# A change to a kernel

A Trainium2 kernel in raw Bass. Each change is traced through the code before it is run; then its result is given, and at the end why.

## The inputs

The reference program's inputs, by name, type and shape:

~~~text
L0_attn_x: float32 [4, 2048, 256]
L0_attn_c_attn_w: float32 [768, 256]
L0_attn_c_attn_b: float32 [768]
L0_attn_q2l_w: float32 [32, 16]
L0_attn_q2l_b: float32 [32]
L0_attn_kv2l_w: float32 [32, 16]
L0_attn_kv2l_b: float32 [32]
L0_attn_l2o_w: float32 [16, 32]
L0_attn_l2o_b: float32 [16]
L0_attn_wqk_w: float32 [32, 32]
L0_attn_wqk_b: float32 [32]
L0_attn_cproj_w: float32 [256, 256]
L0_attn_cproj_b: float32 [256]
L0_ffn_rw1: float32 [256, 1024]
L0_ffn_rb1: float32 [1024]
L0_ffn_rw2: float32 [1024, 8]
L0_ffn_rb2: float32 [8]
L0_ffn_ew1: float32 [8, 256, 1024]
L0_ffn_eb1: float32 [8, 1024]
L0_ffn_ew2: float32 [8, 1024, 256]
L0_ffn_eb2: float32 [8, 256]
~~~

## The kernel

This version passes the check below. Parts that the changes do not touch are left out, as marked.

~~~python
from contextlib import ExitStack
import numpy as np
import concourse.bass as bass
from concourse import mybir
F32 = mybir.dt.float32
F32R = mybir.dt.float32r
BF16 = mybir.dt.bfloat16
U32 = mybir.dt.uint32
ALU = mybir.AluOpType
ACT = mybir.ActivationFunctionType
AX = mybir.AxisListType
P = 128
B, T, C = 4, 2048, 256
N = B * T
H, HD, L = 16, 16, 32
HG = P // L
G = H // HG
CH = 512
NC = T // CH
TT = CH // P
KC = C // P
SLOTS = B * G
SCALE = float(L) ** -0.5
E, CAP, HID = 8, 1024, 1024
MC = HID // P
NEG = -1.0e30
FREE = 1
class Scope:
    def __init__(self, nc, ctx, stage):
        self.nc, self.ctx, self.stage = nc, ctx, stage
    def sb(self, name, shape, dt=F32):
        return self.ctx.enter_context(self.nc.sbuf_tensor(f"{self.stage}_{name}", shape, dt))
    def ps(self, name, shape, dt=F32):
        return self.ctx.enter_context(self.nc.psum_tensor(f"{self.stage}_{name}_bank", shape, dt))
    def sem(self, name):
        return self.ctx.enter_context(self.nc.semaphore(f"{self.stage}_{name}"))
def project_heads(nc, a, d):
# ... lines 38 to 40 left out
    with ExitStack() as ctx:
        s = Scope(nc, ctx, "proj")
        sb, ps, sem = s.sb, s.ps, s.sem
# ... lines 44 to 106 left out
        for free in (q_done, k_full_done, *parts_out, *v_out):
            nc.sync.sem_inc(free, FREE)
        for free, buffers in ((fin_q_ready, OPS), (fin_k_ready, OPS), (parts_done, 2), (k_high_done, 2), (v_copied, 2)):
            nc.sync.sem_inc(free, buffers)
        block = ctx.enter_context(nc.Block())
# ... lines 112 to 124 left out
        def units(c, per, plus=0, bufs=1):
            return c[0] * (NU // bufs * per) + (c[1] // bufs * per + plus)
        def chunks(c, per, plus=0, bufs=1):
# ... lines 128 to 141 left out
            def load(chunk, buf):
                pool.dma_start(xt[:, buf], xt_src[chunk]).then_inc(xt_in[buf], 16)
# ... lines 144 to 284 left out
        def _(dve):
# ... lines 286 to 330 left out
            def values(c):
                buf = c[1] // G % 2
                for pair in range(2):
                    dve.wait_ge(v_ready, chunks(c, 2, pair + 1))
                    dve.wait_ge(v_out[buf], chunks(c, 16 * G, FREE, bufs=2))
                    for t in range(2):
                        last = nc.vector.tensor_tensor(
# ... lines 338 to 354 left out
KS = [(p, c, kt) for p in range(2) for c in range(NC) for kt in range(TT * (c + 1))]
# ... lines 356 to 368 left out
def attend(nc, a, d):
    ITS = SLOTS // 2
    NK = len(KS)
    with ExitStack() as ctx:
        s = Scope(nc, ctx, "att")
        sb, ps, sem = s.sb, s.ps, s.sem
# ... lines 375 to 381 left out
        ident = sb("ident", [P, P])
# ... lines 383 to 413 left out
        for free in (y_done, max_split, *y_out):
            nc.sync.sem_inc(free, FREE)
        block = ctx.enter_context(nc.Block())
# ... lines 417 to 419 left out
        MISC_HEAD = 2
# ... lines 421 to 447 left out
        def load(sp, slot, par, c):
            for dst, f in ((q_st[0:L, c], 0), (q_st[L:2 * L, c], 0), (q_st[2 * L:3 * L, c], 1),
                           (k_st[0:L, par, c], 2), (k_st[L:2 * L, par, c], 3), (k_st[2 * L:3 * L, par, c], 2)):
                sp.dma_start(dst.bitcast(F32), qk_src[slot, c, f]).then_inc(loaded[c], 16)
            sp.dma_start(v_st[:, par, c], d["v"][slot, c]).then_inc(loaded[c], 16)
# ... lines 453 to 586 left out
        def _(act):
            def read_acc(it, n):
                act.wait_ge(weighted, it * NK + last_step(n))
                act.wait_ge(y_done, it * (2 * NC) + (max(n - 1, 0) + FREE))
                nc.scalar.activation(y_raw[:, n % 2], acc[:], ACT.Copy).then_inc(acc_read, 1)
            with act.Fori(0, ITS) as it:
                for k in range(NK):
                    p, c, kt = KS[k]
                    q0 = max(kt - TT * c, 0) * P
                    if k >= 4:
                        act.wait_ge(weighted, it * NK + (k - 3))
                    for j in range(HG):
                        act.wait_ge(scored, it * (HG * NK) + (HG * k + j + 1))
                        nc.scalar.activation(probs[:, k % 4, j, q0:CH], score_ps[(HG * k + j) % 3][:, q0:CH],
                                             ACT.Exp).then_inc(exped, 1)
                    if k and first_of_chunk(k):
                        read_acc(it, chunk_step(k) - 1)
                read_acc(it, 2 * NC - 1)
        @block.gpsimd
        def _(pool):
            nc.gpsimd.memset(k_st[3 * L:3 * L + 2].bitcast(F32), 1.0).then_inc(ones_set, 1)
            zero = pool.to_reg(0.0)
            with pool.Fori(0, ITS) as it:
                for k in range(NK):
                    p, c, kt = KS[k]
                    if kt < TT * c:
                        continue
                    q0 = (kt - TT * c) * P
                    pool.wait_ge(exped, it * (HG * NK) + HG * (k + 1))
                    pool.sem_inc(edge_due, 1)
                    edge = probs[:, k % 4, :, q0:q0 + P]
                    nc.gpsimd.affine_select(out=edge, in_=edge, pattern=[[0, HG], [1, P]], compare_op=ALU.is_ge,
                                            fill=zero, base=0, channel_multiplier=-1).then_inc(masked, 1)
        @block.vector
        def _(dve):
# ... lines 622 to 674 left out
                    use += 1
                divide(it, 2 * NC - 1, MISC_HEAD + use)
# ... lines 677 to 687 stand in the diff
        l2o = sb("l2o", [P, 64])
        kv2l = sb("kv2l", [P, 64])
# ... lines 690 to 699 left out
        ident = sb("ident", [P, P])
        fold8 = sb("fold8", [P, E])
        before_f = sb("before_f", [P, P])
        before = sb("before", [P, P], BF16)
        ones_b = sb("ones_b", [P, P], BF16)
        rev = sb("rev", [P, E])
        head_map = sb("head_map", [64, 64])
        bias_col = sb("bias_col", [64, P])
        ones = sb("ones", [64, P])
# ... lines 709 to 721 stand in the diff
        rstd = sb("rstd", [P, SUBS, TT])
        shift = sb("shift", [P, SUBS, TT])
# ... lines 724 to 729 left out
        top = sb("top", [P, 2, TT])
        cand = sb("cand", [P, 2, TT, E])
        rank = sb("rank", [P, 2, TT])
        hot = sb("hot", [P, 2, TT, E])
        hot_b = sb("hot_b", [P, SUBS, TT, E], BF16)
        seen = sb("seen", [P, E])
        seen_add = sb("seen_add", [P, E])
        seen_b = sb("seen_b", [P, SUBS, E], BF16)
        at_pos = sb("at_pos", [P, 2, TT, E])
        pos = sb("pos", [P, 2 * TT])
# ... lines 740 to 746 stand in the diff
        hid_ps = [ps(f"hid{i}", [P, CH]) for i in range(2)]
        l2_ps = ps("l2", [P, CH])
        small = ps("small", [P, 2, TT, E])
        fold_in = sem("fold_in")
# ... lines 751 to 756 stand in the diff
        mixed = sem("mixed")
        z_done = sem("z_done")
        stats_done = sem("stats_done")
        moments_done = sem("moments_done")
        aggr_due = sem("aggr_due")
        std_done = sem("std_done")
        rstd_done = sem("rstd_done")
        norm_ready = sem("norm_ready")
# ... lines 765 to 769 left out
        turned_copied = sem("turned_copied")
        x1t_split = sem("x1t_split")
        hid_ready = sem("hid_ready")
        hid_done = sem("hid_done")
# ... lines 774 to 780 left out
        slots_done = sem("slots_done")
# ... lines 782 to 784 left out
        x1_out = [sem(f"x1_out{i}") for i in range(ROUND)]
        for free in (z_done, turned_copied, l2_copied, pos_read, *x1_out, hid_ready, logits_ready, x1_done,
                     hid_done, mixed, x1t_split):
            nc.sync.sem_inc(free, FREE)
        nc.sync.sem_inc(rows_free, ROUND)
        block = ctx.enter_context(nc.Block())
        loads = [
            (l2o[:], a["l2o"]), (kv2l[:], a["kv2l"]), (kv2l_b[:], a["kv2l_b"]), (l2o_b[:], a["l2o_b"]),
# ... lines 793 to 805 stand in the diff
            body, r = c
            return body * (ROUND // bufs * per) + (r // bufs * per + plus)
# ... lines 808 to 814 left out
        def is_first(c):
# ... lines 816 to 819 left out
        def _(sp):
            def load(chunk, buf):
                sp.dma_start(yr[:, buf], d["y"].rearrange("b c p t n -> (b c) p t n")[chunk]).then_inc(chunk_in[buf], 16)
                sp.dma_start(xr[:, buf], x_src[chunk]).then_inc(chunk_in[buf], 16)
# ... lines 824 to 839 stand in the diff
            store((0, 0), 0)
            early.load_first(sp)
            def step(c):
                chunk = {k: c[0] * ROUND + (c[1] + k) for k in (1, 3)}
                if not isinstance(c[0], int):
                    chunk = {k: sp.snap(v) for k, v in chunk.items()}
# ... lines 846 to 851 left out
                if not is_first(c):
                    done = after(c, -1)
                    sp.wait_ge(scattered[done[1] % ROUND], count(done, 16 * 2 * TT, 16 * 2 * TT, bufs=ROUND))
                    sp.sem_inc(rows_free, 1)
# ... lines 856 to 868 stand in the diff
            def bias(c):
                sub = c[1] % SUBS
                pool.wait_ge(chunk_in[sub], count(c, 32, 32, bufs=SUBS))
                if c[1] >= SUBS:
                    pool.wait_ge(z_done, count(c, 2, 2 - 2 * SUBS + FREE))
                nc.gpsimd.tensor_tensor(xb[:, sub], xr[:, sub], b_out[:].unsqueeze(1).broadcast_to([P, TT, C]),
                                        ALU.add).then_inc(biased, 1)
# ... lines 876 to 882 stand in the diff
                        x1[:, c[1] % ROUND, kt % TT, :], None, bounds_check=last_slot, oob_is_err=False,
                    ).then_inc(scattered[c[1] % ROUND], 16)
# ... lines 885 to 896 left out
        def _(pe):
# ... lines 898 to 902 left out
            for g in range(G):
                half = 64 * (g % 2)
# ... lines 905 to 988 left out
        def _(act):
# ... lines 990 to 992 left out
            def deviation(c):
                act.wait_ge(moments_done, count(c, TT, TT))
                nc.scalar.activation(std[:, c[1] % SUBS], moments[:, c[1] % SUBS, :, 1], ACT.Sqrt,
                                     bias=eps[:]).then_inc(std_done, 1)
            def norm(c, tiles):
                sub, buf = c[1] % SUBS, c[1] % ROUND
                act.wait_ge(norm_ready, count(c, 1, 1))
# ... lines 1000 to 1006 stand in the diff
                    act.wait_ge(y_turned, count(c, KC, k + 1))
                    if not is_first(c):
                        act.wait_ge(mixed, count(c, 2, FREE))
                    nc.scalar.activation(yt[:, k], xt_ps[k][:], ACT.Copy).then_inc(turned_copied, 1)
            def step(c):
                ahead = not is_last(c, 1)
# ... lines 1013 to 1030 left out
            deviation((0, 0))
            norm((0, 0), range(TT))
            run_steps(act, step)
# ... lines 1034 to 1039 stand in the diff
            nc.vector.tensor_copy(head_map[:], mix_ps[0][0:64, 0, 0:64]).then_inc(folded, 1)
            nc.vector.tensor_scalar(bias_col[:], ones[:], mix_ps[0][0:64, 0, 64:65], l2o_b[:], ALU.mult, ALU.add).then_inc(folded, 1)
            dve.wait_ge(folded, 4)
            nc.vector.tensor_copy(w_out[:], mix_ps[1][:]).then_inc(folded, 1)
            nc.vector.tensor_tensor(b_out[:], xt_ps[0][:, 0:C], cproj_b[:], ALU.add).then_inc(folded, 1)
            dve.wait_ge(consts_in, 16 * (len(loads) - FOLD_LOADS))
            nc.vector.tensor_copy(before[:], before_f[:]).then_inc(folded, 1)
# ... lines 1047 to 1053 left out
            def moments_of(c):
                sub = c[1] % SUBS
                for i in range(2):
                    dve.wait_ge(mixed, count(c, 2, i + 1 + FREE))
                    dve.wait_ge(biased, count(c, 1, 1))
                    if c[1] >= SUBS:
                        dve.wait_ge(x1_done, count(c, TT, TT - TT * SUBS + FREE))
                    nc.vector.tensor_tensor(z[:, sub, 2 * i:2 * i + 2], mix_ps[i][:], xb[:, sub, 2 * i:2 * i + 2],
                                            ALU.add).then_inc(z_done, 1)
                for t in range(TT):
                    if t % 2 == 0:
                        dve.wait_ge(z_done, count(c, 2, t // 2 + 1 + FREE))
                    nc.vector.bn_stats(stats[:, sub, t], z[:, sub, t]).then_inc(stats_done, 1)
                for t in range(TT):
                    dve.wait_ge(stats_done, count(c, TT, t + 1))
                    dve.sem_inc(aggr_due, 1)
                    nc.vector.bn_aggr(moments[:, sub, t], stats[:, sub, t]).then_inc(moments_done, 1)
                dve.wait_ge(std_done, count(c, 1, 1))
                nc.vector.reciprocal(rstd[:, sub], std[:, sub]).then_inc(rstd_done, 1)
# ... lines 1073 to 1079 stand in the diff
                    dve.wait_ge(step_done, count(c, STEPS, first + i + 1))
                return len(steps)
            rev_b = rev[:].unsqueeze(1).broadcast_to([P, TT, E])
            def wide(ap):
                return ap.unsqueeze(2).broadcast_to([P, TT, E])
            def choose(c):
                dve.wait_ge(logits_ready, count(c, 1, 1 + FREE))
                v = nc.vector
                sub, ci = c[1] % SUBS, c[0] * ROUND + c[1]
                n = chained(c, 0, [lambda: v.tensor_tensor(logits[:], small[:, 0], rb2[:], ALU.add)])
                for k, vals in enumerate((logits, rest)):
                    n += chained(c, n, [
# ... lines 1092 to 1094 left out
                        lambda: v.tensor_reduce(rank[:, k], cand[:, k], AX.X, ALU.max),
                        lambda: v.tensor_tensor(hot[:, k], wide(rank[:, k]), rev_b, ALU.is_equal),
                    ])
# ... lines 1098 to 1106 stand in the diff
                    lambda: v.tensor_reduce(seen_add[:], hot_b[:, sub].rearrange("p t e -> p e t"), AX.X, ALU.add),
                    lambda: v.tensor_tensor(seen[:], seen[:], seen_add[:], ALU.add)])
                return n
            def place(c, n):
                v = nc.vector
                sub, ci = c[1] % SUBS, c[0] * ROUND + c[1]
                for k in range(2):
                    dve.wait_ge(pos_ready, count(c, 1, 1))
                    last = v.tensor_tensor(at_pos[:, k], hot[:, k], small[:, 1], ALU.mult)
                last.then_inc(pos_read, 1)
                dve.wait_ge(pos_read, count(c, 1, 1 + FREE))
                flat = rank[:].rearrange("p k t -> p (k t)")
                n += chained(c, n, [
                    lambda: v.tensor_reduce(pos[:], at_pos[:].rearrange("p k t e -> p (k t) e"), AX.X, ALU.add),
                    lambda: v.tensor_scalar(fits[:], pos[:], float(CAP), None, ALU.is_lt),
# ... lines 1122 to 1132 stand in the diff
                if not is_first(c):
                    n = choose(after(c, -1))
# ... lines 1135 to 1140 left out
            place((0, NCH - 1), choose((0, NCH - 1)))
class ExpertOperands:
    def __init__(self, nc, ctx, a):
# ... lines 1144 to 1149 stand in the diff
        self.b2 = s.sb("b2", [P, SUBS, C])
        self.ident_in = s.sem("ident_in")
# ... lines 1152 to 1157 left out
    def load_biases(self, sp, e, sub):
        for dst, src in ((self.b1[:, sub], self.a["eb1"][e]), (self.b2[:, sub], self.a["eb2"][e])):
# ... lines 1160 to 1165 stand in the diff
def experts(nc, a, d, early):
    ITS = E // SUBS
    HALVES = SUBS * CAP // CH
# ... lines 1169 to 1177 stand in the diff
        w2_low = sb("w2_low", [P, SUBS, MC, C], F32R)
        rows_high = sb("rows_high", [P, 2, KC, CH], F32R)
        rows_low = sb("rows_low", [P, 2, KC, CH], F32R)
# ... lines 1181 to 1186 stand in the diff
        eo_ps = [ps(f"eo{i}", [P, 2, C]) for i in range(2)]
        rows_in = [sem(f"rows_in{i}") for i in range(HALVES)]
# ... lines 1189 to 1192 left out
        turned_copied = sem("turned_copied")
        hid_high_done = sem("hid_high_done")
        hid_ready = sem("hid_ready")
# ... lines 1196 to 1207 stand in the diff
            body(ITS - 1, True)
        @block.sync
        def _(sp):
            def load_rows(h, q):
                sp.dma_start(rows[:, q], rows_src[h]).then_inc(rows_in[q], 16)
            for q in range(HALVES):
                load_rows(q, q)
            def body(it, half, ahead, expert_ahead):
                for q in range(HALVES):
                    if ahead is not None and q % 2 == 0:
                        sp.wait_ge(weights_split, it * (2 * SUBS) + (q + 2))
# ... lines 1219 to 1239 stand in the diff
                    pe.wait_ge(turned_copied, it * (KC * HALVES) + ((KC * q + max(k - 1, 0) if q or k else 0) + FREE))
                    for t in range(TT):
                        last = nc.tensor.transpose(xt_ps[k][:, t * P:(t + 1) * P], rows[:, q % HALVES, t, k * P:(k + 1) * P], ident[:])
                    last.then_inc(turned, 1)
            def first(it, q):
# ... lines 1245 to 1257 left out
            def second(it, q):
# ... lines 1259 to 1269 left out
            def body(it, last):
                for q in range(HALVES):
                    first(it, q)
                    if not last or q + 1 < HALVES:
                        turn(it, q + 1)
                    second(it, q)
# ... lines 1276 to 1278 left out
        def _(act):
# ... lines 1280 to 1290 left out
            def body(it, last):
                for q in range(HALVES):
                    if q % 2 == 0:
                        act.wait_ge(b_in[q // 2], it * 32 + 32)
                    for m in range(MC):
                        act.wait_ge(hid_ready, it * (MC * HALVES) + (MC * q + m + 1 + FREE))
                        nc.scalar.activation(hid_high[:, m], hid_ps[m % 4][:], ACT.Relu, bias=b1[:, q // 2, m:m + 1])
# ... lines 1298 to 1303 stand in the diff
                        high_weights(it, q // 2 + 1)
            high_weights(0, 0)
# ... lines 1306 to 1308 left out
        def _(dve):
            def low_weights(it, sub):
                for i, (w, high, low) in enumerate(((w1, w1_high, w1_low), (w2, w2_high, w2_low))):
                    dve.wait_ge(weights_high, it * (2 * SUBS) + (2 * sub + i + 1))
                    nc.vector.tensor_tensor(low[:, sub % SUBS], w[:, sub % SUBS], high[:, sub % SUBS].bitcast(F32),
                                            ALU.subtract).then_inc(weights_split, 1)
            def rows_of(it, q):
                for k in range(KC):
# ... lines 1317 to 1332 stand in the diff
                                                ALU.subtract).then_inc(hid_done, 1)
                    if not last or q + 1 < HALVES:
# ... lines 1335 to 1472 stand in the diff
    angle = np.outer(np.arange(T, dtype=f), inv).astype(f)
    cos = np.tile(np.repeat(np.cos(angle), 2, axis=1).T, (HG, 1)).astype(f)
    sin = np.tile(np.repeat(np.sin(angle), 2, axis=1).T, (HG, 1)).astype(f)
# ... lines 1476 to 1478 left out
    rot[1, even + 1, even], rot[1, even, even + 1] = -1.0, 1.0
    row = np.arange(P)
# ... lines 1481 to 1486 stand in the diff
    }
def laid_out(w):
# ... lines 1489 to 1493 left out
    bias = w["L0_attn_c_attn_b"]
    return {
# ... lines 1496 to 1502 left out
        "b_v": np.tile(bias[2 * C:], (P, 1)),
        "b_small": np.stack([np.tile(w[f"L0_attn_{n}_b"], HG) for n in ("q2l", "kv2l", "wqk")], axis=1),
# ... lines 1505 to 1508 left out
        "kv2l_b": np.tile(w["L0_attn_kv2l_b"], HG)[:, None],
        "l2o_b": np.tile(w["L0_attn_l2o_b"], HG)[:, None],
        "cproj_t": w["L0_attn_cproj_w"].T,
        "cproj_b": np.tile(w["L0_attn_cproj_b"], (P, 1)),
        "rw1": w["L0_ffn_rw1"], "rw2": w["L0_ffn_rw2"],
        "rb1": w["L0_ffn_rb1"].reshape(MC, P).T,
        "rb2": np.tile(w["L0_ffn_rb2"], (P, TT, 1)),
        "ew1": w["L0_ffn_ew1"], "ew2": w["L0_ffn_ew2"],
        "eb1": w["L0_ffn_eb1"].reshape(E, MC, P).transpose(0, 2, 1),
        "eb2": np.tile(w["L0_ffn_eb2"][:, None, :], (1, P, 1)),
    }
def program(nc, a, out):
    def scratch(name, shape, dt=F32):
        return nc.dram_tensor(name, shape, dt, kind="Internal").ap()
    d = {
        "qk": scratch("qk_parts", (SLOTS + 1, NC, 4, P, CH)),
        "v": scratch("v_tokens", (SLOTS + 1, NC, P, TT, HG * L)),
# ... lines 1526 to 1546 stand in the diff
    nc = bacc.Bacc("TRN2", target_bir_lowering=False, num_devices=1)
    arrays = {**laid_out({k: np.asarray(v) for k, v in inputs.items()}), **const_arrays()}
# ... lines 1549 to 1555 left out
~~~

## The check

Each version is built for the chip and then run in the instruction-level simulator with its race detector on. The run must end, and the outputs must be finite and agree with the reference within bounds. A version can fail by a data race, a semaphore race, a deadlock, NaN or inf, wrong values, a read of memory that it has not written, or a refusal by the build. The simulator fills memory that was never written with NaN and refuses most reads of bytes that still belong to an earlier tile.

## Change 1, to the kernel above

~~~diff
--- before.py
+++ after.py
@@ -677,11 +677,13 @@
 EPS = 1e-5
 SUBS = 2
 DROPPED = 65536
-def mix_and_route(nc, a, d, keep_on_chip, early):
+TAGS = 3
+ROW = C + TAGS
+ROW_ID, FIRST, GAP = C, C + 1, C + 2
+def mix_and_route(nc, a, d, early):
     NCH = B * NC
     ROUND = 4
     BODIES = (NCH - 1) // ROUND
-    gather_idx, kept, top_vals = keep_on_chip
     with ExitStack() as ctx:
         s = Scope(nc, ctx, "mix")
         sb, ps, sem = s.sb, s.ps, s.sem
@@ -709,13 +711,15 @@
         w_out = sb("w_out", [P, KC, C])
         b_out = sb("b_out", [P, C])
         eps = sb("eps", [P, 1])
-        zero_rows = sb("zero_rows", [P, 2048])
+        empty_rows = sb("empty_rows", [P, 8, ROW])
+        empty_ids = sb("empty_ids", [P, 8])
+        row_ids = sb("row_ids", [P, B * NC, TT])
         yr = sb("yr", [P, SUBS, TT, C])
         yt = sb("yt", [P, KC, CH])
         xr = sb("xr", [P, SUBS, TT, C])
         xb = sb("xb", [P, SUBS, TT, C])
         z = sb("z", [P, SUBS, TT, C])
-        x1 = sb("x1", [P, ROUND, TT, C])
+        x1 = sb("x1", [P, ROUND, TT, ROW])
         stats = sb("stats", [P, SUBS, TT, 6])
         moments = sb("moments", [P, SUBS, TT, 2])
         std = sb("std", [P, SUBS, TT])
@@ -740,7 +744,6 @@
         fits = sb("fits", [P, 2 * TT])
         slot = sb("slot", [P, 2 * TT])
         off = sb("off", [P, 2 * TT])
-        clipped = sb("clipped", [P, 2 * TT])
         scatter_idx = sb("scatter_idx", [P, SUBS, 2 * TT], U32)
         mix_ps = [ps(f"mix{i}", [P, 2, C]) for i in range(2)]
         xt_ps = [ps(f"xt{i}", [P, CH]) for i in range(2)]
@@ -751,6 +754,8 @@
         consts_in = sem("consts_in")
         set_up = sem("set_up")
         folded = sem("folded")
+        ids_in = sem("ids_in")
+        empty_set = sem("empty_set")
         disp_zeroed = sem("disp_zeroed")
         chunk_in = [sem(f"chunk_in{i}") for i in range(SUBS)]
         biased = sem("biased")
@@ -793,13 +798,14 @@
             (cproj[:], a["cproj_t"].rearrange("(g r) n -> r g n", r=64)), (cproj_b[:], a["cproj_b"]),
             (rw1[:], a["rw1"].rearrange("(k p) n -> p k n", p=P)), (rb1[:], a["rb1"]),
             (rw2[:, :, 0:E], a["rw2"].rearrange("(m p) n -> p m n", p=P)), (rb2[:], a["rb2"]), (ident[:], a["ident"]),
-            (fold8[:], a["fold8"]), (before_f[:], a["before"]), (rev[:], a["rev"]),
+            (fold8[:], a["fold8"]), (before_f[:], a["before"]), (rev[:], a["rev"]), (row_ids[:], a["row_ids"]),
         ]
         FOLD_LOADS = 6
-        SET_UP = 7
+        SET_UP = 6
         FOLDED = 8
         disp_rows = d["disp"].rearrange("(i p r) c -> i p (r c)", p=P, r=8)
         x_src = a["x"].rearrange("(i t p) c -> i p t c", p=P, t=TT)
+        z_rows = d["z"][0:N].rearrange("(i p t) c -> i p t c", p=P, t=TT)
         def after(c, k):
             return c[0], c[1] + k
         def count(c, per, plus=0, bufs=1):
@@ -824,16 +830,18 @@
             def store(c, chunk):
                 sp.wait_ge(x1_done, count(c, TT, TT + FREE))
                 buf = c[1] % ROUND
-                sp.dma_start(d["x1"][chunk], x1[:, buf].rearrange("p t c -> p (t c)")).then_inc(x1_out[buf], 16)
+                sp.dma_start(z_rows[chunk], x1[:, buf, :, 0:C]).then_inc(x1_out[buf], 16)
             for dst, src in loads[:FOLD_LOADS]:
                 sp.dma_start(dst, src).then_inc(fold_in, 16)
+            sp.dma_start(empty_ids[:], a["empty_ids"]).then_inc(ids_in, 16)
             load(0, 0)
             for dst, src in loads[FOLD_LOADS:]:
                 sp.dma_start(dst, src).then_inc(consts_in, 16)
             load(1, 1)
-            sp.wait_ge(set_up, SET_UP)
+            sp.wait_ge(empty_set, 2)
             for i in range(E):
-                sp.dma_start(disp_rows[i], zero_rows[:]).then_inc(disp_zeroed, 16)
+                sp.dma_start(disp_rows[i], empty_rows[:].rearrange("p r c -> p (r c)")).then_inc(disp_zeroed, 16)
+            sp.dma_start(d["z"][N:N + P], empty_rows[:, 0, 0:C]).then_inc(disp_zeroed, 16)
             sp.wait_ge(y_turned, KC)
             sp.wait_ge(biased, 1)
             load(2, 0)
@@ -856,13 +864,14 @@
             run_steps(sp, step)
             for i in range(ROUND):
                 sp.wait_ge(x1_out[i], 16 * NCH // ROUND + FREE)
+            sp.wait_ge(disp_zeroed, 16 * (E + 1))
         @block.gpsimd
         def _(pool):
             pool.memset(eps[:], EPS).then_inc(set_up, 1)
             pool.memset(ones[:], 1.0).then_inc(set_up, 1)
             pool.memset(seen[:], 0.0).then_inc(set_up, 1)
             pool.memset(seen_b[:], 0.0).then_inc(set_up, 1)
-            pool.memset(zero_rows[:], 0.0).then_inc(set_up, 1)
+            pool.memset(empty_rows[:], 0.0).then_inc(empty_set, 1)
             pool.memset(ones_b[:], 1.0).then_inc(set_up, 1)
             pool.wait_ge(folded, FOLDED - 2)
             last_slot = pool.to_reg(E * CAP - 1)
@@ -876,7 +885,7 @@
             def scatter(c):
                 pool.wait_ge(slots_done, count(c, 1, 1))
                 pool.sem_inc(scatter_due, 1)
-                pool.wait_ge(disp_zeroed, 16 * E)
+                pool.wait_ge(disp_zeroed, 16 * (E + 1))
                 for kt in range(2 * TT):
                     pool.indirect_dma_start(
                         d["disp"], bass.IndirectOffsetOnAxis(ap=scatter_idx[:, c[1] % SUBS, kt:kt + 1], axis=0),
@@ -1000,7 +1009,7 @@
                 act.wait_ge(rows_free, count(c, 1, 1))
                 act.wait_ge(x1_out[buf], count(c, 16, FREE, bufs=ROUND))
                 for t in tiles:
-                    nc.scalar.activation(x1[:, buf, t], z[:, sub, t], ACT.Identity, bias=shift[:, sub, t:t + 1],
+                    nc.scalar.activation(x1[:, buf, t, 0:C], z[:, sub, t], ACT.Identity, bias=shift[:, sub, t:t + 1],
                                          scale=rstd[:, sub, t:t + 1]).then_inc(x1_done, 1)
             def copy_y(c):
                 for k in range(KC):
@@ -1034,6 +1043,9 @@
         @block.vector
         def _(dve):
             nc.vector.memset(rw2[:, :, E:L], 0.0).then_inc(set_up, 1)
+            dve.wait_ge(ids_in, 16)
+            dve.wait_ge(empty_set, 1)
+            nc.vector.tensor_copy(empty_rows[:, :, ROW_ID].bitcast(U32), empty_ids[:]).then_inc(empty_set, 1)
             dve.wait_ge(set_up, SET_UP)
             dve.wait_ge(fold_in, 16 * FOLD_LOADS)
             dve.wait_ge(folded, 1)
@@ -1073,7 +1085,7 @@
                 dve.wait_ge(rstd_done, count(c, 1, 1))
                 nc.vector.scalar_tensor_tensor(shift[:, sub], moments[:, sub, :, 0], -1.0, rstd[:, sub],
                                                ALU.mult, ALU.mult).then_inc(norm_ready, 1)
-            STEPS = 22
+            STEPS = 20
             def chained(c, first, steps):
                 for i, issue in enumerate(steps):
                     issue().then_inc(step_done, 1)
@@ -1098,9 +1110,7 @@
                     if k == 0:
                         n += chained(c, n, [
                             lambda: v.scalar_tensor_tensor(rest[:], hot[:, 0], -3.0e38, logits[:], ALU.mult, ALU.add)])
-                n += chained(c, n, [
-                    lambda: v.tensor_copy(seen_b[:, sub], seen[:]),
-                    lambda: v.tensor_copy(top_vals[:, ci], top[:].rearrange("p k t -> p (k t)"))])
+                n += chained(c, n, [lambda: v.tensor_copy(seen_b[:, sub], seen[:])])
                 nc.vector.tensor_tensor(hot_b[:, sub], hot[:, 0], hot[:, 1], ALU.add).then_inc(hot_done, 1)
                 dve.wait_ge(hot_done, count(c, 1, 1))
                 n += chained(c, n, [
@@ -1122,11 +1132,11 @@
                     lambda: v.tensor_scalar(off[:], fits[:], -float(DROPPED), float(DROPPED + E * CAP), ALU.mult, ALU.add),
                     lambda: v.scalar_tensor_tensor(slot[:], flat, -float(CAP), pos[:], ALU.mult, ALU.add)])
                 dve.wait_ge(rows_free, count(c, 1, ROUND - 1))
-                n += chained(c, n, [
-                    lambda: v.tensor_tensor(scatter_idx[:, sub], slot[:], off[:], ALU.add),
-                    lambda: v.tensor_scalar(clipped[:], pos[:], float(CAP - 1), float(E * CAP), ALU.min, ALU.add)])
-                v.tensor_copy(kept[:, ci], fits[:])
-                v.scalar_tensor_tensor(gather_idx[:, ci], flat, -float(CAP), clipped[:], ALU.mult, ALU.add).then_inc(slots_done, 1)
+                n += chained(c, n, [lambda: v.tensor_tensor(scatter_idx[:, sub], slot[:], off[:], ALU.add)])
+                tags = x1[:, c[1] % ROUND]
+                v.tensor_copy(tags[:, :, ROW_ID].bitcast(U32), row_ids[:, ci])
+                v.tensor_copy(tags[:, :, FIRST], rank[:, 0])
+                v.tensor_tensor(tags[:, :, GAP], top[:, 1], top[:, 0], ALU.subtract).then_inc(slots_done, 1)
                 assert n == STEPS, n
             def step(c):
                 split_x1(c)
@@ -1144,6 +1154,7 @@
         s = Scope(nc, ctx, "exp")
         self.a = a
         self.ident = s.sb("ident", [P, P])
+        self.rev = s.sb("rev", [P, E])
         self.w1 = s.sb("w1", [P, SUBS, KC, HID])
         self.w2 = s.sb("w2", [P, SUBS, MC, C])
         self.b1 = s.sb("b1", [P, SUBS, MC])
@@ -1160,6 +1171,7 @@
             sp.dma_start(dst, src).then_inc(self.b_in[sub], 16)
     def load_first(self, sp):
         sp.dma_start(self.ident[:], self.a["ident"]).then_inc(self.ident_in, 16)
+        sp.dma_start(self.rev[:], self.a["rev"]).then_inc(self.ident_in, 16)
         for sub in range(SUBS):
             self.load_weights(sp, sub, sub)
             self.load_biases(sp, sub, sub)
@@ -1169,9 +1181,16 @@
     with ExitStack() as ctx:
         s = Scope(nc, ctx, "exp")
         sb, ps, sem = s.sb, s.ps, s.sem
-        ident, w1, w2, b1, b2 = early.ident, early.w1, early.w2, early.b1, early.b2
+        ident, rev, w1, w2, b1, b2 = early.ident, early.rev, early.w1, early.w2, early.b1, early.b2
         ident_in, w_in, b_in = early.ident_in, early.w_in, early.b_in
-        rows = sb("rows", [P, HALVES, TT, C])
+        rows = sb("rows", [P, HALVES, TT, ROW])
+        row_ids = sb("row_ids", [P, HALVES, TT], U32)
+        is_first = sb("is_first", [P, HALVES, TT])
+        other = sb("other", [P, HALVES, TT])
+        ratio = sb("ratio", [P, HALVES, TT])
+        total = sb("total", [P, HALVES, TT])
+        share = sb("share", [P, HALVES, TT])
+        rev_here = sb("rev_here", [P, SUBS])
         w1_high = sb("w1_high", [P, SUBS, KC, HID], F32R)
         w1_low = sb("w1_low", [P, SUBS, KC, HID], F32R)
         w2_high = sb("w2_high", [P, SUBS, MC, C], F32R)
@@ -1181,6 +1200,7 @@
         hid = sb("hid", [P, 2, CH])
         hid_high = sb("hid_high", [P, MC, CH], F32R)
         hid_low = sb("hid_low", [P, MC, CH], F32R)
+        eo_sum = sb("eo_sum", [P, 2, TT, C])
         eo = sb("eo", [P, 2, TT, C])
         xt_ps = [ps(f"xt{i}", [P, CH]) for i in range(KC)]
         hid_ps = [ps(f"hid{i}", [P, CH]) for i in range(4)]
@@ -1196,12 +1216,21 @@
         hid_done = sem("hid_done")
         eo_ready = sem("eo_ready")
         eo_done = sem("eo_done")
-        eo_out = [sem(f"eo_out{i}") for i in range(2)]
-        for free in (turned_copied, eo_done, eo_ready, hid_ready, hid_done, *eo_out):
+        eo_weighed = sem("eo_weighed")
+        add_due = sem("add_due")
+        expert_added = sem("expert_added")
+        reload_due = sem("reload_due")
+        rev_copied = sem("rev_copied")
+        first_done = sem("first_done")
+        other_done = sem("other_done")
+        ratio_done = sem("ratio_done")
+        total_done = sem("total_done")
+        share_done = sem("share_done")
+        added = [sem(f"added{i}") for i in range(2)]
+        for free in (turned_copied, eo_done, eo_ready, hid_ready, hid_done, expert_added):
             nc.sync.sem_inc(free, FREE)
         block = ctx.enter_context(nc.Block())
         rows_src = d["disp"].rearrange("(h t p) c -> h p t c", p=P, t=TT)
-        eo_dst = d["eo"].rearrange("(h t p) c -> h p t c", p=P, t=TT)
         def run_bodies(engine, body):
             with engine.Fori(0, ITS - 1) as it:
                 body(it, False)
@@ -1219,21 +1248,37 @@
                         early.load_weights(sp, expert_ahead[q // 2], q // 2)
                     if ahead is not None:
                         sp.wait_ge(turned, it * (KC * HALVES) + KC * (q + 1))
+                        sp.sem_inc(reload_due, 1)
+                        sp.wait_ge(other_done, it * HALVES + (q + 1))
                         load_rows(ahead[q], q)
-                    sp.wait_ge(eo_done, it * (2 * HALVES) + (2 * (q + 1) + FREE))
-                    sp.dma_start(eo_dst[half[q]], eo[:, q % 2]).then_inc(eo_out[q % 2], 16)
                     if ahead is not None and q % 2:
+                        sp.wait_ge(eo_done, it * (2 * HALVES) + (2 * (q + 1) + FREE))
                         early.load_biases(sp, expert_ahead[q // 2], q // 2)
             with sp.Fori(0, ITS - 1) as it:
                 body(it, [sp.snap(it * HALVES + q) for q in range(HALVES)],
                      [sp.snap(it * HALVES + (HALVES + q)) for q in range(HALVES)],
                      [sp.snap(it * SUBS + (SUBS + i)) for i in range(SUBS)])
             body(ITS - 1, [(ITS - 1) * HALVES + q for q in range(HALVES)], None, None)
-            for i in range(2):
-                sp.wait_ge(eo_out[i], 16 * ITS * HALVES // 2 + FREE)
+        @block.gpsimd
+        def _(pool):
+            def body(it):
+                for q in range(HALVES):
+                    pool.wait_ge(eo_weighed, it * (TT * HALVES) + TT * (q + 1))
+                    pool.sem_inc(add_due, 1)
+                    for t in range(TT):
+                        pool.indirect_dma_start(
+                            d["z"], bass.IndirectOffsetOnAxis(ap=row_ids[:, q, t:t + 1], axis=0),
+                            eo[:, q % 2, t, :], None, compute_op=ALU.add,
+                        ).then_inc(added[q % 2], 16)
+                    if q % 2:
+                        for i in range(2):
+                            pool.wait_ge(added[i], it * (16 * TT * HALVES // 2) + 16 * TT * (q // 2 + 1))
+                            pool.sem_inc(expert_added, 1)
+            with pool.Fori(0, ITS) as it:
+                body(it)
         @block.tensor
         def _(pe):
-            pe.wait_ge(ident_in, 16)
+            pe.wait_ge(ident_in, 32)
             def turn(it, q):
                 pe.wait_ge(rows_in[q % HALVES], it * 16 + 16 * (q // HALVES + 1))
                 for k in range(KC):
@@ -1298,6 +1343,8 @@
                         act.wait_ge(hid_done, it * (MC * HALVES) + (max(MC * q + m - 1, 0) + FREE))
                         nc.scalar.activation(hid[:, m % 2], hid_ps[m % 4][:], ACT.Relu,
                                              bias=b1[:, q // 2, m:m + 1]).then_inc(hid_high_done, 1)
+                    act.wait_ge(other_done, it * HALVES + (q + 1))
+                    nc.scalar.activation(ratio[:, q], other[:, q], ACT.Exp).then_inc(ratio_done, 1)
                     if not last or q + 1 < HALVES:
                         rows_of(it, q + 1)
                     if q % 2 == 0 and not (last and q):
@@ -1317,16 +1364,38 @@
                     dve.wait_ge(rows_high_done, it * (KC * HALVES) + (KC * q + k + 1))
                     nc.vector.tensor_tensor(rows_low[:, q % 2, k], xt_ps[k][:], rows_high[:, q % 2, k].bitcast(F32),
                                             ALU.subtract).then_inc(turned_copied, 1)
+            def read_tags(it, q):
+                dve.wait_ge(rows_in[q], it * 16 + 16)
+                dve.wait_ge(expert_added, it * (2 * SUBS) + (2 * (q // 2) + FREE))
+                nc.vector.tensor_copy(row_ids[:, q], rows[:, q, :, ROW_ID].bitcast(U32))
+                nc.vector.tensor_scalar(is_first[:, q], rows[:, q, :, FIRST], rev_here[:, q // 2:q // 2 + 1], 2.0,
+                                        ALU.is_equal, ALU.mult).then_inc(first_done, 1)
+                dve.wait_ge(first_done, it * HALVES + (q + 1))
+                nc.vector.scalar_tensor_tensor(other[:, q], is_first[:, q], -1.0, rows[:, q, :, GAP],
+                                               ALU.add, ALU.mult).then_inc(other_done, 1)
+            def weights_of(it, q):
+                dve.wait_ge(ratio_done, it * HALVES + (q + 1))
+                nc.vector.tensor_scalar(total[:, q], ratio[:, q], 1.0, None, ALU.add).then_inc(total_done, 1)
+                dve.wait_ge(total_done, it * HALVES + (q + 1))
+                nc.vector.reciprocal(share[:, q], total[:, q]).then_inc(share_done, 1)
             def add_bias(it, q):
-                dve.wait_ge(eo_out[q % 2], it * (16 * HALVES // 2) + (16 * (q // 2) + FREE))
                 if q % 2 == 0:
                     dve.wait_ge(b_in[q // 2], it * 32 + 32)
                 for i in range(2):
                     dve.wait_ge(eo_ready, it * (2 * HALVES) + (2 * q + i + 1 + FREE))
-                    nc.vector.tensor_tensor(eo[:, q % 2, 2 * i:2 * i + 2], eo_ps[i][:],
+                    nc.vector.tensor_tensor(eo_sum[:, q % 2, 2 * i:2 * i + 2], eo_ps[i][:],
                                             b2[:, q // 2].unsqueeze(1).broadcast_to([P, 2, C]), ALU.add).then_inc(eo_done, 1)
+                dve.wait_ge(share_done, it * HALVES + (q + 1))
+                for t in range(TT):
+                    if t % 2 == 0:
+                        dve.wait_ge(eo_done, it * (2 * HALVES) + (2 * q + t // 2 + 1 + FREE))
+                    nc.vector.tensor_scalar(eo[:, q % 2, t], eo_sum[:, q % 2, t], share[:, q, t:t + 1], None,
+                                            ALU.mult).then_inc(eo_weighed, 1)
             def body(it, last):
+                nc.vector.tensor_copy(rev_here[:], rev[:, bass.ds(it * SUBS, SUBS)]).then_inc(rev_copied, 1)
+                dve.wait_ge(rev_copied, it + 1)
                 for q in range(HALVES):
+                    read_tags(it, q)
                     for m in range(MC):
                         dve.wait_ge(hid_high_done, it * (MC * HALVES) + (MC * q + m + 1))
                         nc.vector.tensor_tensor(hid_low[:, m], hid[:, m % 2], hid_high[:, m].bitcast(F32),
@@ -1335,138 +1404,87 @@
                         rows_of(it, q + 1)
                     if q % 2 == 0 and not (last and q):
                         low_weights(it, q // 2 + 1)
+                    weights_of(it, q)
                     add_bias(it, q)
+            dve.wait_ge(ident_in, 32)
             low_weights(0, 0)
             rows_of(0, 0)
             run_bodies(dve, body)
-def combine(nc, a, d, keep_on_chip, out):
+def normalize(nc, d, out):
     NCH = B * NC
-    ITS = NCH // SUBS
-    gather_idx, kept, top_vals = keep_on_chip
     with ExitStack() as ctx:
         s = Scope(nc, ctx, "fin")
         sb, sem = s.sb, s.sem
-        gap = sb("gap", [P, NCH, TT])
-        ratio = sb("ratio", [P, NCH, TT])
-        total = sb("total", [P, NCH, TT])
-        inv = sb("inv", [P, NCH, TT])
-        weight = sb("weight", [P, NCH, 2 * TT])
-        w_here = sb("w_here", [P, SUBS, 2 * TT])
         eps = sb("eps", [P, 1])
-        x1 = sb("x1", [P, SUBS, TT, C])
-        eo = sb("eo", [P, SUBS, 2 * TT, C])
-        half_z = sb("half_z", [P, SUBS, TT, C])
-        z = sb("z", [P, SUBS, TT, C])
-        stats = sb("stats", [P, SUBS, TT, 6])
-        moments = sb("moments", [P, SUBS, TT, 2])
-        std = sb("std", [P, SUBS, TT])
-        rstd = sb("rstd", [P, SUBS, TT])
-        shift = sb("shift", [P, SUBS, TT])
+        z = sb("z", [P, NCH, TT, C])
+        stats = sb("stats", [P, NCH, TT, 6])
+        moments = sb("moments", [P, NCH, TT, 2])
+        std = sb("std", [P, NCH, TT])
+        rstd = sb("rstd", [P, NCH, TT])
+        shift = sb("shift", [P, NCH, TT])
         result = sb("result", [P, SUBS, TT, C])
         set_up = sem("set_up")
-        gap_done = sem("gap_done")
-        ratio_done = sem("ratio_done")
-        weights = sem("weights")
-        x1_in = [sem(f"x1_in{i}") for i in range(SUBS)]
-        gathered = [sem(f"gathered{i}") for i in range(SUBS)]
-        w_copied = sem("w_copied")
-        half_done = sem("half_done")
-        z_done = sem("z_done")
+        z_in = [sem(f"z_in{i}") for i in range(NCH)]
         stats_done = sem("stats_done")
         moments_done = sem("moments_done")
-        aggr_due = sem("aggr_due")
         std_done = sem("std_done")
         rstd_done = sem("rstd_done")
         norm_ready = sem("norm_ready")
         result_done = sem("result_done")
         stored = [sem(f"stored{i}") for i in range(SUBS)]
-        for free in (*stored, result_done):
-            nc.sync.sem_inc(free, FREE)
         block = ctx.enter_context(nc.Block())
         out_dst = out.rearrange("b (i t p) c -> (b i) p t c", p=P, t=TT)
+        z_src = d["z"][0:N].rearrange("(i p t) c -> i p t c", p=P, t=TT)
         @block.gpsimd
         def _(pool):
             pool.memset(eps[:], EPS).then_inc(set_up, 1)
-            for ci in range(NCH):
-                if ci >= SUBS:
-                    pool.wait_ge(z_done, TT * (ci - 1))
-                for kt in range(2 * TT):
-                    pool.indirect_dma_start(
-                        eo[:, ci % SUBS, kt, :], None, d["eo"],
-                        bass.IndirectOffsetOnAxis(ap=gather_idx[:, ci, kt:kt + 1], axis=0),
-                    ).then_inc(gathered[ci % SUBS], 16)
         @block.sync
         def _(sp):
-            def load(ci, sub):
-                sp.dma_start(x1[:, sub].rearrange("p t c -> p (t c)"), d["x1"][ci]).then_inc(x1_in[sub], 16)
-            def body(it, ci, ahead):
-                for sub in range(SUBS):
-                    if ahead is not None:
-                        sp.wait_ge(half_done, it * (SUBS * TT) + TT * (sub + 1))
-                        load(ahead[sub], sub)
-                    sp.wait_ge(result_done, it * (SUBS * TT) + (TT * (sub + 1) + FREE))
-                    sp.dma_start(out_dst[ci[sub]], result[:, sub]).then_inc(stored[sub], 16)
-            for sub in range(SUBS):
-                load(sub, sub)
-            with sp.Fori(0, ITS - 1) as it:
-                body(it, [sp.snap(it * SUBS + i) for i in range(SUBS)], [sp.snap(it * SUBS + (SUBS + i)) for i in range(SUBS)])
-            body(ITS - 1, [(ITS - 1) * SUBS + i for i in range(SUBS)], None)
+            for ci in range(NCH):
+                sp.dma_start(z[:, ci], z_src[ci]).then_inc(z_in[ci], 16)
+            for ci in range(NCH):
+                sp.wait_ge(result_done, TT * (ci + 1))
+                sp.dma_start(out_dst[ci], result[:, ci % SUBS]).then_inc(stored[ci % SUBS], 16)
             for i in range(SUBS):
-                sp.wait_ge(stored[i], 16 * ITS + FREE)
+                sp.wait_ge(stored[i], 16 * NCH // SUBS)
         @block.scalar
         def _(act):
-            act.wait_ge(gap_done, 1)
-            nc.scalar.activation(ratio[:], gap[:], ACT.Exp).then_inc(ratio_done, 1)
+            def deviation(ci):
+                act.wait_ge(moments_done, TT * (ci + 1))
+                nc.scalar.activation(std[:, ci], moments[:, ci, :, 1], ACT.Sqrt, bias=eps[:]).then_inc(std_done, 1)
+            def apply(ci):
+                act.wait_ge(norm_ready, ci + 1)
+                if ci >= SUBS:
+                    act.wait_ge(stored[ci % SUBS], 16 * (ci // SUBS))
+                for t in range(TT):
+                    nc.scalar.activation(result[:, ci % SUBS, t], z[:, ci, t], ACT.Identity, bias=shift[:, ci, t:t + 1],
+                                         scale=rstd[:, ci, t:t + 1]).then_inc(result_done, 1)
             act.wait_ge(set_up, 1)
-            with act.Fori(0, ITS) as it:
-                for sub in range(SUBS):
-                    act.wait_ge(moments_done, it * (SUBS * TT) + TT * (sub + 1))
-                    nc.scalar.activation(std[:, sub], moments[:, sub, :, 1], ACT.Sqrt, bias=eps[:]).then_inc(std_done, 1)
-                    act.wait_ge(norm_ready, it * SUBS + (sub + 1))
-                    act.wait_ge(stored[sub], it * 16 + FREE)
-                    for t in range(TT):
-                        nc.scalar.activation(result[:, sub, t], z[:, sub, t], ACT.Identity, bias=shift[:, sub, t:t + 1],
-                                             scale=rstd[:, sub, t:t + 1]).then_inc(result_done, 1)
+            deviation(0)
+            for ci in range(NCH):
+                if ci + 1 < NCH:
+                    deviation(ci + 1)
+                apply(ci)
         @block.vector
         def _(dve):
-            first, second = top_vals[:, :, 0:TT], top_vals[:, :, TT:2 * TT]
-            nc.vector.tensor_tensor(gap[:], second, first, ALU.subtract).then_inc(gap_done, 1)
-            dve.wait_ge(ratio_done, 1)
-            nc.vector.tensor_scalar(total[:], ratio[:], 1.0, None, ALU.add).then_inc(weights, 1)
-            dve.wait_ge(weights, 1)
-            nc.vector.reciprocal(inv[:], total[:]).then_inc(weights, 1)
-            dve.wait_ge(weights, 2)
-            nc.vector.tensor_tensor(ratio[:], ratio[:], inv[:], ALU.mult).then_inc(weights, 1)
-            nc.vector.tensor_tensor(weight[:, :, 0:TT], inv[:], kept[:, :, 0:TT], ALU.mult).then_inc(weights, 1)
-            dve.wait_ge(weights, 4)
-            nc.vector.tensor_tensor(weight[:, :, TT:2 * TT], ratio[:], kept[:, :, TT:2 * TT], ALU.mult).then_inc(weights, 1)
-            dve.wait_ge(weights, 5)
-            with dve.Fori(0, ITS) as it:
-                for sub in range(SUBS):
-                    nc.vector.tensor_copy(w_here[:, sub], weight[:, it * SUBS + sub]).then_inc(w_copied, 1)
-                    dve.wait_ge(w_copied, it * SUBS + (sub + 1))
-                    dve.wait_ge(x1_in[sub], it * 16 + 16)
-                    dve.wait_ge(gathered[sub], it * (16 * 2 * TT) + 16 * 2 * TT)
-                    dve.wait_ge(result_done, it * (SUBS * TT) + FREE)
-                    for t in range(TT):
-                        nc.vector.scalar_tensor_tensor(half_z[:, sub, t], eo[:, sub, t], w_here[:, sub, t:t + 1], x1[:, sub, t],
-                                                       ALU.mult, ALU.add).then_inc(half_done, 1)
-                    for t in range(TT):
-                        dve.wait_ge(half_done, it * (SUBS * TT) + (TT * sub + t + 1))
-                        nc.vector.scalar_tensor_tensor(z[:, sub, t], eo[:, sub, TT + t], w_here[:, sub, TT + t:TT + t + 1],
-                                                       half_z[:, sub, t], ALU.mult, ALU.add).then_inc(z_done, 1)
-                    for t in range(TT):
-                        dve.wait_ge(z_done, it * (SUBS * TT) + (TT * sub + t + 1))
-                        nc.vector.bn_stats(stats[:, sub, t], z[:, sub, t]).then_inc(stats_done, 1)
-                    for t in range(TT):
-                        dve.wait_ge(stats_done, it * (SUBS * TT) + (TT * sub + t + 1))
-                        dve.sem_inc(aggr_due, 1)
-                        nc.vector.bn_aggr(moments[:, sub, t], stats[:, sub, t]).then_inc(moments_done, 1)
-                    dve.wait_ge(std_done, it * SUBS + (sub + 1))
-                    nc.vector.reciprocal(rstd[:, sub], std[:, sub]).then_inc(rstd_done, 1)
-                    dve.wait_ge(rstd_done, it * SUBS + (sub + 1))
-                    nc.vector.scalar_tensor_tensor(shift[:, sub], moments[:, sub, :, 0], -1.0, rstd[:, sub],
-                                                   ALU.mult, ALU.mult).then_inc(norm_ready, 1)
+            def moments_of(ci):
+                dve.wait_ge(z_in[ci], 16)
+                for t in range(TT):
+                    nc.vector.bn_stats(stats[:, ci, t], z[:, ci, t]).then_inc(stats_done, 1)
+                for t in range(TT):
+                    dve.wait_ge(stats_done, TT * ci + t + 1)
+                    nc.vector.bn_aggr(moments[:, ci, t], stats[:, ci, t]).then_inc(moments_done, 1)
+            def scales_of(ci):
+                dve.wait_ge(std_done, ci + 1)
+                nc.vector.reciprocal(rstd[:, ci], std[:, ci]).then_inc(rstd_done, 1)
+                dve.wait_ge(rstd_done, ci + 1)
+                nc.vector.scalar_tensor_tensor(shift[:, ci], moments[:, ci, :, 0], -1.0, rstd[:, ci],
+                                               ALU.mult, ALU.mult).then_inc(norm_ready, 1)
+            moments_of(0)
+            for ci in range(NCH):
+                if ci + 1 < NCH:
+                    moments_of(ci + 1)
+                scales_of(ci)
 def const_arrays():
     f = np.float32
     inv = (f(1.0) / np.power(f(10000.0), np.arange(0, L, 2, dtype=f) / f(L))).astype(f)
@@ -1481,6 +1499,8 @@
     return {
         "cos": cos, "sin": sin, "rot": rot, "ident": np.eye(P, dtype=f),
         "rev": np.tile(E - np.arange(E, dtype=f), (P, 1)),
+        "row_ids": ((np.arange(B * NC)[None, :, None] * P + row[:, None, None]) * TT + np.arange(TT)).astype(f),
+        "empty_ids": (N + (row[:, None] * 8 + np.arange(8)) % P).astype(f),
         "before": (row[:, None] < row[None, :]).astype(f),
         "fold8": ((row[:, None] % L) == np.arange(E)[None, :]).astype(f),
         "mask": np.where(row[None, :] > row[:, None], NEG, 0.0).astype(f),
@@ -1526,21 +1546,16 @@
         "y": scratch("y_heads", (B, NC, P, TT, C)),
     }
     d |= {
-        "x1": scratch("x1_rows", (B * NC, P, TT * C)),
-        "disp": scratch("dispatched", (E * CAP, C)),
-        "eo": scratch("expert_out", (E * CAP, C)),
+        "z": scratch("z_rows", (N + P, C)),
+        "disp": scratch("dispatched", (E * CAP, ROW)),
     }
-    with ExitStack() as ctx:
-        keep = Scope(nc, ctx, "keep")
-        keep_on_chip = (keep.sb("gather_idx", [P, B * NC, 2 * TT], U32), keep.sb("kept", [P, B * NC, 2 * TT]),
-                        keep.sb("top_vals", [P, B * NC, 2 * TT]))
-        project_heads(nc, a, d)
-        attend(nc, a, d)
-        with ExitStack() as expert_ctx:
-            early = ExpertOperands(nc, expert_ctx, a)
-            mix_and_route(nc, a, d, keep_on_chip, early)
-            experts(nc, a, d, early)
-        combine(nc, a, d, keep_on_chip, out)
+    project_heads(nc, a, d)
+    attend(nc, a, d)
+    with ExitStack() as expert_ctx:
+        early = ExpertOperands(nc, expert_ctx, a)
+        mix_and_route(nc, a, d, early)
+        experts(nc, a, d, early)
+    normalize(nc, d, out)
 def kernel(**inputs):
     import concourse.bacc as bacc
     from concourse.bass_utils import run_bass_kernel_spmd
~~~

### Trace

1. Hunks in order.
 - Mix constants and signature: `ROW = 259`; `keep_on_chip` goes.
 - Mix tiles: `zero_rows` becomes `empty_rows` [P,8,259]; `empty_ids` and `row_ids` are new; `x1` widens; `clipped` goes. Semaphores `ids_in` and `empty_set` are new.
 - Loads: `row_ids` added, `SET_UP` 6, `z_rows`.
 - SP: the store goes to `z`, the fill has nine DMAs, a final `disp_zeroed` wait is added.
 - Pool: `empty_set` memset, scatter waits 16*(E+1). ACT writes `x1[..., 0:C]`.
 - DVE: ids into `empty_rows`, `STEPS` 20, three tag writes in `place`.
 - Experts: `rev`, tags, shares, `eo_sum`, a Pool block of accumulating scatters into `z`; the `eo` store goes.
 - `combine` becomes `normalize`. Constants and scratch follow.

2. Setup. `set_up` gets eps, ones, seen, seen_b, ones_b from Pool and rw2 from DVE: 6 = `SET_UP`. For `empty_set`, Pool's memset gives 1, DVE waits for 1 and adds the second, SP waits for 2. DVE's own increment follows its wait, so only the memset can meet it. SP issues the `empty_ids` DMA before it waits, so no cycle forms.

3. Fill. `"(i p r) c"` gives 8*128*8 = 8192 rows of 259. The ninth DMA zeroes `z[N:N+P]` from columns 0:C. Scatter waits for all 144, the full sum of nine DMAs, so partial counts do no harm.

4. Are tags written before the scatter reads them? `place` writes ROW_ID, FIRST and GAP, and only the last carries `slots_done`. DVE is strict FIFO, and `last.then_inc(pos_read, 1)` relies on the same covering of an earlier write. Inputs `rank` and `top` come from the chained steps of `choose` for the same chunk.

5. Is the tag slot free? `rows_free` starts at 4 and DVE waits for c+3. At c=0 that is 3; at c=4 it is 7, so three scatters are done, chunk 0 among them, the last user of slot 0; at c=15 it is 18, chunks 0..13. The x1 store may still read columns 0:C while DVE writes 256..258. These are disjoint bytes; `rw2[:, :, E:L]` against the load of `rw2[:, :, 0:E]` is the same interleaving, also unordered.

6. Steps count: two chained entries removed (top_vals, clipped), 22 to 20.

7. Layout. `z_rows` puts (i,p,t) at i*512+4p+t; `row_ids` is (i*128+p)*4+t, the same. `normalize` reads by the same map and writes through the old `(i t p)` output map. Ids up to 8319 convert exactly through fp32.

8. Weights. FIRST = E-e of the first choice. `rev_here` holds E-expert. A first choice gives (2-1)*GAP, a second gives -GAP; share is 1/(1+exp(...)), the softmax of the pair in both cases. An unplaced choice is never scattered, hence adds nothing. An empty row has FIRST = 0, which no `rev` matches, GAP = 0 and share 0.5: finite.

9. Tag reads: `rows_in[q]` needs it*16+16. SP reloads slot q only after `turned` and after `other_done` it*4+q+1, past DVE's last tag read. One DMA per `rows_in` is in flight, so no foreign increment can meet a wait.

10. Exp chain: ACT waits `other_done`; DVE waits `ratio_done`, `total_done`, `share_done`. Next trip's `other` write comes after DVE has waited `ratio_done`. `rev_here` is read after `rev_copied` it+1; `rev` arrives before `ident_in` 32, two DMAs.

11. `eo` and `row_ids` reuse. Per q, four DMAs add 64 to `added[q%2]`. At q=1 Pool waits it*128+64 on both, at q=3 it*128+128, then adds 1 twice. `expert_added` runs 1, 3, 5. DVE asks for 1 at q=0,1, 3 at q=2,3, and 5 at q=0 of the next trip. So `eo[:, 0]` of q=0 is drained before q=2 rewrites it. `eo_sum` is read after `eo_done` 2q+1+FREE and then 2q+2+FREE.

12. Can this deadlock? DVE at q=2 waits for Pool's q=1 adds, which need `eo_weighed` 8, issued by DVE at q=1 already. PE's `second(1)` follows `turn(2)`, whose copies are made by `rows_of(it, 2)` before `add_bias(1)`. SP's bias reload waits `eo_done` of q=1 or q=3, which needs nothing SP still owes. No cycle; the last body skips the reloads.

13. Repeated destinations. An expert holds a token once, since the two choices differ. Pool finishes one expert before the next, so a token's two adds are ordered. In one DMA the 128 consecutive disp rows, if empty, carry ids N+(8p+r)%128: all distinct.

14. Across DMAs of one expert, do empty rows meet? An expert with more than 128 empty slots has tiles t and t+1 both adding into z rows N..N+127 with no wait between them. The Trainium skill says accumulates on the same bytes in flight can lose an add. No reader takes those rows: `z_src` stops at N. Wrong output is therefore impossible from this, but the accesses are unordered in DRAM. Whether it arises depends on routing: 16384 choices meet 8192 slots, yet a lightly loaded expert can fall below 896. The printed lines do not show how indirect targets are checked; the old scatters into `disp` also ran unordered on one queue, though at distinct rows.

15. Space in experts: 35424 early (with `rev`) + 16576 rows + 65536 split weights + 16384 split rows + 4096 + 32768 hid + 16384 eo pair, about 187.6 KB with the small tiles, below about 208 KiB. PSUM banks stay 2+4+2 = 8. In mix, the dropped keep tiles (1536) exceed the growth.

16. Normalize: ACT's `deviation(ci+1)` waits TT*(ci+2), issued by DVE before `scales_of(ci)`; fine at 0, 7 and 15. `result` slot reuse waits `stored` 16*(ci//2). Waits on `z_in`, `std_done` and `rstd_done` cover DVE's reads of `z`, `std` and `rstd`. The dropped `aggr_due` had no waiter in the printed lines.

17. Operands: accumulating DMA is issued from GpSimd, where it is legal; `tensor_scalar` takes a [P,1] scalar and an immediate; no new PSUM user on Pool.

18. Weighing. Every consumed byte is ordered. The riskiest new access is the accumulating scatter: real rows are closed by `pool.wait_ge(added[i], ...)`, and only the discarded rows of step 14 can overlap. A pass is forecast, with a DRAM race on those rows as the main alternative.

Verdict before the run: it passes the check (chance of passing: 66 in 100).

### Result

The version failed with a data race.

~~~text
RaceCondition: Single-core race (core 0)
READ(z_rows) without proper synchronization with prior op WRITE(z_rows) that updates exp_added0 to 96, but this READ only waited on exp_added0 >= 64. Both are SDMA packets (numbered per (queue, engine) ring, over the whole run, in the order their producers registered them): prior is packet #153 on SWDGE queue 0 (qPoolDynamic) engine 12; current is packet #154 on SWDGE queue 0 (qPoolDynamic) engine 12: same ring (engine 12), but no packet from #153 up to (not including) #154 carries DMB, and a bit on the later packet itself orders nothing before it. Remedy: DMB on the earlier packet (or one bet [cut]
Prior Instruction I-13912 :  PL DMACopy out=[dt.float32@z_rows_set:[[256, 8320], [1, 256]]] in=[dt.float32@exp_eo_set+256:[[2048, 128], [1, 256]], dt.uint32@exp_row_ids_set+9:[[16, 128], [1, 1]], R[Pool_last_index_13910]] queue=qPoolDynamic mode=Copy oob_is_err=True cce_op=AluOpType.add single_packet=False ant_dge_precooked=False  update:S[exp_added0]+=16
Current Instruction I-13915 :  PL DMACopy out=[dt.float32@z_rows_set:[[256, 8320], [1, 256]]] in=[dt.float32@exp_eo_set+512:[[2048, 128], [1, 256]], dt.uint32@exp_row_ids_set+10:[[16, 128], [1, 1]], R[Pool_last_index_13913]] queue=qPoolDynamic mode=Copy oob_is_err=True cce_op=AluOpType.add single_packet=False ant_dge_precooked=False  update:S[exp_added0]+=16
~~~

## Trying a fix

Step 14 found it. With `q` = 2, I-13912 (ids +9, `t` = 1) raises `exp_added0` to 96; I-13915 (ids +10, `t` = 2) reads `z_rows` after Pool waited only for 64. A wait after every accumulate orders all pairs; it also covers `q` = 0 against `q` = 1.

~~~diff
--- before.py
+++ after.py
@@ -1271,4 +1271,5 @@
                             eo[:, q % 2, t, :], None, compute_op=ALU.add,
                         ).then_inc(added[q % 2], 16)
+                        pool.wait_ge(added[q % 2], it * (16 * TT * HALVES // 2) + (16 * TT * (q // 2) + 16 * (t + 1)))
                     if q % 2:
                         for i in range(2):
~~~

Pool now has one accumulate in flight, so each read of `z_rows` follows every earlier write. The counts run 16 to 64 for `q` = 0 and 1, and 80 to 128 for `q` = 2 and 3, plus 128 per trip, which matches the old waits. Each wait depends only on a DMA already issued, so no cycle forms. No space is added. The remaining risk is a later fault, in `normalize` or the values, that this race hid. Chance of passing: 86 in 100.

The patched version passed the check.

The run confirms that one wait per accumulate closes the race and that the outputs agree with the reference; the patched version was not run on a chip. The patch cures the fault but adds more order than needed: accumulates on distinct token rows now wait too, so the overlap of the eight DMAs of an expert is given up. The `% P` in `empty_ids`, which makes the ids repeat, is another place to mend, but without it the ids run to N+1023, so `z` and the DMA that zeroes its rows from N on would have to cover 1024 such rows instead of `P`.

## Why change 1 failed

The deciding rule is in the message and the Trainium skill: packets on one ring do not order a read after an earlier write, and an accumulate reads its destination. The message prints the whole of `z_rows` and names no row. That the shared rows are dump rows follows from the code, since the token ids within an expert are distinct. The reported pair is not the first pair of accumulates without a wait between them, which fits a comparison by rows. Before the change each half went by a plain store to its own rows of `d["eo"]`, so no row was shared. On a chip an add could be lost, but only in rows >= N, which `z_src = d["z"][0:N]` never loads. The output would be unharmed (not run).

The trace in hindsight. Step 14 failed. It found the pair, "tiles t and t+1 both adding into z rows N..N+127 with no wait between them", then set it aside because "No reader takes those rows". Each accumulate reads the row itself, and the check fails on an unordered read of DRAM rows that an earlier DMA writes, whatever becomes of the value.

The step also leaned on "The printed lines do not show how indirect targets are checked". If the whole of `z` were compared, any two such DMAs would clash; if rows were compared, `% P` clashes whenever slots s and s+128 are both empty. Both readings point to a race for a lightly loaded expert. The load was left as a mere possibility, though `empty_ids` exists precisely for unfilled slots.

Step 18 repeated the slip by weighing "Every consumed byte is ordered" instead of every access. The patched version still reuses dump rows, within an expert and between experts, but each accumulate now waits for the one before it. The byte totals of step 15, the counts of step 11 and the ids of step 7 recount correctly.

To carry over. When a change adds accumulating scatters with padding rows, check that the padding ids are distinct over all DMAs in flight between two completion waits, or that each DMA waits for every earlier one that shares a row with it, because an accumulate reads its destination even where no later code uses it.
